# Layered graph network with propagation, attention and staged diffusion over eight graphs

A Trainium2 kernel in raw Bass, and a series of changes to it. Each change is traced through the code, then its result is given.

The first phase is a software pipeline over eight graphs: iteration t works on batches t - 1 to t + 3 at once, with a rolled middle given by `LOOP_FROM` and `LOOP_TO` and unrolled ends. The tensor engine fills two shared PSUM banks, `side_bank`, in the fixed order of `SIDE_ORDER`; `take` waits on `side_free`, and the scalar and vector engines read each bank after `side_full` and give it back. Attention tiles pass through `tm`, `tr`, `pt_hi` and `pt_lo`, counted by `scored`, `p_tr`, `p_hi` and `p_lo`. The second phase handles two groups of four graphs through a four-slot `ring` of PSUM banks, with `ring_free` raised by the vector engine and `ring_full` by the tensor engine. Operands are split into high and low parts, so a product of two split operands is three matmuls.

## The inputs

The reference program's inputs, by name, type and shape:

~~~text
x: float32 [8, 1024, 128]
adj: float32 [1024, 1024]
L0_gnn_W: float32 [128, 128]
L0_gnn_b: float32 [128]
L1_gnn_w: float32 [128, 128]
L1_gnn_a_src: float32 [128]
L1_gnn_a_dst: float32 [128]
L2_gnn_g_w: float32 [257]
L2_gnn_g_b: float32 []
L2_gnn_weight: float32 [128, 128]
L2_gnn_bias: float32 [128]
L3_gnn_weight_1: float32 [128, 128, 7]
~~~

## The kernel

This version passes the check below. Parts that the changes do not touch are left out, as marked.

~~~python
import concourse.bass as bass
from concourse import mybir
from contextlib import ExitStack
B, N, C = 8, 1024, 128
P = 128
T = N // P
HALF = N // 2
HT = T // 2
PAIRS = T // 2
EPS = 1e-5
SLOPE = 0.2
MASKED = -3.0e38
KDIM = 7
GROUP = 4
STAGES = 3
SIDE_STEPS = [("hT0", 1), ("hT1", 1), ("h1_0", 1), ("h1_1", 1), ("L0p0", 2),
              ("BT0", -1), ("BT1", -1), ("L0p1", 2), ("D0", 1), ("D1", 1),
              ("L0w0", 2), ("L0w1", 2), ("L2p0", -1), ("L2p1", -1), ("L2w0", -1), ("L2w1", -1)]
OFFSET = dict(SIDE_STEPS)
PROLOGUE = [("L0p0", 0), ("L0p1", 0), ("L0w0", 0), ("L0w1", 0),
            ("hT0", 0), ("hT1", 0), ("h1_0", 0), ("h1_1", 0), ("D0", 0), ("D1", 0),
            ("L0p0", 1), ("L0p1", 1), ("L0w0", 1), ("L0w1", 1)]
SIDE_ORDER = PROLOGUE + [(s, t + o) for t in range(B + 1) for s, o in SIDE_STEPS if 0 <= t + o < B]
SIDE_INDEX = {}
for _n, _key in enumerate(SIDE_ORDER):
    SIDE_INDEX.setdefault(_key, _n)
LOOP_FROM, LOOP_TO = 2, 5
def known(v):
    return isinstance(v, int)
def exists(b):
    return not known(b) or 0 <= b < B
def side(step, b):
    if known(b):
        return SIDE_INDEX[step, b] % 2, SIDE_INDEX[step, b] // 2
    first = OFFSET[step] + LOOP_FROM
    n = SIDE_INDEX[step, first]
    assert all(SIDE_INDEX[step, first + k] == n + k * len(SIDE_STEPS) for k in range(LOOP_TO - LOOP_FROM))
    return n % 2, (b - first) * (len(SIDE_STEPS) // 2) + n // 2
def wait(eng, sem, value):
    if not known(value) or value > 0:
        eng.wait_ge(sem, value)
def build(nc, x, adj, W0, b0, w1, a_src, a_dst, g_w, g_b, W2, bias2, W3, out):
    f32, f32r, bf16 = mybir.dt.float32, mybir.dt.float32r, mybir.dt.bfloat16
    ALU, ACT = mybir.AluOpType, mybir.ActivationFunctionType
    ctx = ExitStack()
    with ctx:
        x1_dram = nc.dram_tensor("x1_scratch", (B, P, N), f32, kind="Internal").ap()
        x3_dram = nc.dram_tensor("x3_scratch", (B, P, N), f32, kind="Internal").ap()
        def sem(name):
            return ctx.enter_context(nc.semaphore(name))
        def keep(name, shape, dt=f32):
            return ctx.enter_context(nc.sbuf_tensor(name, shape, dt))
        at_hi = keep("at_hi", [P, T, N], f32r)
        at_lo = keep("at_lo", [P, T, N], f32r)
        ident = keep("ident", [P, P])
        neg_half = keep("neg_half", [P, T])
        phase1 = ExitStack()
        def sb(name, shape, dt=f32):
            return phase1.enter_context(nc.sbuf_tensor(name, shape, dt))
        with ExitStack() as setup:
            a_nat = setup.enter_context(nc.sbuf_tensor("a_nat", [P, T, N], f32))
# ... lines 62 to 77 left out
        h1_lo = sb("h1_lo", [P, N], f32r)
        ot_hi = sb("ot_hi", [P, N], f32r)
        ot_lo = sb("ot_lo", [P, N], f32r)
        avt = sb("avt", [P, N])
        w0t_hi = sb("w0t_hi", [P, C], f32r)
# ... lines 83 to 88 left out
        w2r_hi = sb("w2r_hi", [P, C], f32r)
        w2r_lo = sb("w2r_lo", [P, C], f32r)
        ident_r = sb("ident_r", [P, P], f32r)
        b0_row = sb("b0_row", [P, C])
        bias2_row = sb("bias2_row", [P, C])
        gw_row = sb("gw_row", [P, 2 * C + 1])
        gb_col = sb("gb_col", [P, 1])
        hw_row = sb("hw_row", [P, 2, C])
        c_row = sb("c_row", [P, C])
        wait_cell = sb("wait_cell", [P, 4])
        junk = sb("junk", [P, 2, C])
        dm = sb("dm", [P, T])
        s_col = sb("s_col", [P, T])
        b1 = sb("b1", [P, T])
        b2 = sb("b2", [P, T])
        ct = sb("ct", [P, 5, T])
        slopes = sb("slopes", [P, T])
        rsum = sb("rsum", [P, T])
        rinv = sb("rinv", [P, T])
# ... lines 108 to 121 left out
        def sb2(name, shape, dt=f32):
            return phase2.enter_context(nc.sbuf_tensor(name, shape, dt))
        xg = sb2("xg", [P, GROUP, T, C])
        v = [sb2(f"v{k}", [P, T, GROUP, C]) for k in (2, 1)]
        uu_hi = [sb2(f"uu_hi{k}", [P, T, GROUP * C], f32r) for k in range(2)]
        uu_lo = [sb2(f"uu_lo{k}", [P, T, GROUP * C], f32r) for k in range(2)]
        h3 = sb2("h3", [P, T, C])
        ht_hi = sb2("ht_hi", [P, N], f32r)
# ... lines 130 to 139 left out
        tr = [ctx.enter_context(nc.psum_tensor(f"tr{k}", [P, N], f32)) for k in range(2)]
        pv_bank = ctx.enter_context(nc.psum_tensor("pv_bank", [P, HALF], f32))
        misc = ctx.enter_context(nc.psum_tensor("misc", [P, HALF], f32))
        side_bank = [ctx.enter_context(nc.psum_tensor(f"side{k}", [P, HALF], f32)) for k in range(2)]
# ... lines 144 to 168 left out
        def filled(step, b):
            k, n = side(step, b)
            return side_full[k], n + 1
        def drained(step, b):
            k, n = side(step, b)
            return side_free[k], n + 1
        LN_STEPS = [11, 10, 10]
        PAIR_STEPS = 7
        COEF_STEPS = PAIR_STEPS * PAIRS
# ... lines 178 to 210 left out
        V_STEPS = GROUP * T
        S_STEPS = STAGES * T
        RING_STEPS = V_STEPS + S_STEPS
        block = ctx.enter_context(nc.Block())
        @block.sync
        def _(sp):
            sp.dma_start(xc[:, :, :], x[0].rearrange("(k p) c -> p k c", p=P)).then_inc(x_in, 16)
            for k in range(4):
                sp.dma_start(a_nat[:, 2 * k:2 * k + 2, :],
                             adj[2 * k * P:(2 * k + 2) * P, :].rearrange("(k p) n -> p k n", p=P)
                             ).then_inc(adj_in[k], 16)
            def load_x(b):
                wait(sp, *drained("L0w1", b - 1))
                sp.dma_start(xc[:, :, :], x[b:b + 1].rearrange("o (k p) c -> p (o k) c", p=P)
                             if known(b) else
                             x[bass.ds(b, 1)].rearrange("o (k p) c -> p (o k) c", p=P)).then_inc(x_in, 16)
            def one(dram, b):
                return (dram[b:b + 1] if known(b) else dram[bass.ds(b, 1)]).rearrange("o p n -> p (o n)")
            def store_x1(b):
                wait(sp, *drained("L0w1", b))
                sp.dma_start(one(x1_dram, b), xa[:, :, :].rearrange("p k c -> p (k c)")).then_inc(x1_stored, 16)
            def load_x1(b):
                wait(sp, x3_stored, 16 * b)
                wait(sp, x1_stored, 16 * (b + 1))
                sp.dma_start(xb[:, :, :].rearrange("p k c -> p (k c)"), one(x1_dram, b)).then_inc(x1_loaded, 16)
            def store_x3(b):
                wait(sp, *drained("L2w1", b))
                sp.dma_start(one(x3_dram, b), xb[:, :, :].rearrange("p k c -> p (k c)")).then_inc(x3_stored, 16)
            def iteration(t):
                if exists(t + 2):
                    store_x1(t + 2)
                if exists(t + 3):
                    load_x(t + 3)
                if exists(t - 1):
                    store_x3(t - 1)
                if exists(t):
                    load_x1(t)
# ... lines 248 to 250 left out
            load_x(2)
            for t in range(0, LOOP_FROM):
                iteration(t)
            with sp.Fori(LOOP_FROM, LOOP_TO) as t:
                iteration(t)
            for t in range(LOOP_TO, B + 1):
                iteration(t)
            sp.wait_ge(x3_stored, 16 * B)
            sp.dma_start(w3_raw[:, :, :], W3).then_inc(w3_in, 16)
            with sp.Fori(0, B // GROUP) as g:
                sp.wait_ge(out_stored, g * (16 * T))
                for b in range(GROUP):
                    sp.dma_start(xg[:, b].rearrange("p k c -> p (k c)"),
                                 x3_dram[bass.ds(g * GROUP + b, 1)].rearrange("o p n -> p (o n)")
                                 ).then_inc(xg_in[b], 16)
                for i in range(T):
                    sp.wait_ge(stage_sum, g * S_STEPS + 2 * T + i + 1)
                    sp.dma_start(out[bass.ds(g * GROUP, GROUP), i * P:(i + 1) * P, :].rearrange("b p c -> p b c"),
                                 xg[:, :, i, :]).then_inc(out_stored, 16)
            sp.wait_ge(out_stored, (B // GROUP) * 16 * T)
        @block.gpsimd
        def _(pool):
# ... lines 273 to 284 left out
            def coefficients(L, b):
                wait(pool, h_ready[L], b)
                norm_coefficients(pool, st[L], lt[L], rstd[L][:, :], nb[L][:, :], stats[L], b + 1,
                                  ln_step[L], LN_STEPS[L] * b, d_col[:, :] if L == 0 else None)
# ... lines 289 to 294 left out
            def bias_xc(b):
                wait(pool, h_ready[0], b + 1)
                nc.gpsimd.tensor_tensor(xc[:, :, :], xc[:, :, :],
                                        b0_row[:, :].unsqueeze(1).broadcast_to([P, T, C]),
                                        ALU.add).then_inc(xc_biased, 1)
            def h1_low(b):
                wait(pool, h1_hi_done, b + 1)
                nc.gpsimd.tensor_tensor(h1_lo[:, :], h1s[:, :], h1_hi[:, :].bitcast(f32),
                                        ALU.subtract).then_inc(h1_lo_done, 1)
            def pair_coefficients(b, p):
# ... lines 305 to 310 left out
                wait(pool, coef_step, base)
                nc.gpsimd.tensor_tensor(t0, s_col[:, cols], dm[:, cols], ALU.add).then_inc(coef_step, 1)
                pool.wait_ge(coef_step, base + 1)
                nc.gpsimd.tensor_tensor(t2, t0, slopes[:, cols], ALU.mult).then_inc(coef_step, 1)
                nc.gpsimd.tensor_scalar(t1, t0, 0.0, 1.0 - SLOPE, ALU.max, ALU.mult).then_inc(coef_step, 1)
                pool.wait_ge(coef_step, base + 3)
                nc.gpsimd.tensor_tensor(m, t1, t2, ALU.add).then_inc(coef_step, 1)
                nc.gpsimd.tensor_tensor(t3, s_col[:, cols], slopes[:, cols], ALU.mult).then_inc(coef_step, 1)
                pool.wait_ge(coef_step, base + 5)
                nc.gpsimd.tensor_tensor(b1[:, cols], s_col[:, cols], m, ALU.subtract).then_inc(coef_step, 1)
                nc.gpsimd.tensor_tensor(b2[:, cols], t3, m, ALU.subtract).then_inc(coef_step, 1)
            def u2_low(b):
                wait(pool, u2_hi, b + 1)
                nc.gpsimd.tensor_tensor(u_lo[:, :], hn[:, :, :].rearrange("p k c -> p (k c)"),
                                        u_hi[:, :].bitcast(f32), ALU.subtract).then_inc(u2_lo, 1)
# ... lines 326 to 335 left out
            def iteration(t):
                if exists(t):
                    h1_low(t)
                    pair_coefficients(t, 2)
                if exists(t + 2):
                    g_low(t + 2)
                    bias_xc(t + 2)
                if exists(t - 1):
                    coefficients(2, t - 1)
                if exists(t):
                    pair_coefficients(t, 3)
                if exists(t - 1):
                    u2_low(t - 1)
                if exists(t + 1):
                    pair_coefficients(t + 1, 0)
                if exists(t + 2):
                    coefficients(1, t + 2)
                if exists(t - 1):
                    bias_xb(t - 1)
                if exists(t + 3):
                    coefficients(0, t + 3)
                if exists(t + 1):
                    pair_coefficients(t + 1, 1)
# ... lines 359 to 376 left out
            with pool.Fori(0, B // GROUP) as g:
                for b in range(GROUP):
                    gb = g * GROUP + b
                    pool.wait_ge(h3_ready, gb)
                    norm_coefficients(pool, st3, lt3, rstd3[:, :], nb3[:, :], stats3, gb + 1,
                                      ln3_step, gb * 10, None)
        @block.scalar
        def _(act):
# ... lines 385 to 431 left out
            def split_h1(b):
                wait(act, pv_done, PAIRS * b)
                wait(act, *drained("h1_1", b))
                nc.scalar.activation(h1_hi[:, :], h1s[:, :], ACT.Copy).then_inc(h1_hi_done, 1)
# ... lines 436 to 459 left out
            def evacuate_av(b, h):
                wait(act, pv_done, PAIRS * b + 2 * h + 2)
                nc.scalar.activation(avt[:, h * HALF:(h + 1) * HALF], pv_bank[:, :],
                                     ACT.Copy).then_inc(av_read, 1)
# ... lines 464 to 468 left out
            def iteration(t):
                if exists(t - 1):
                    pt_high(t - 1, 3)
                if exists(t + 1):
                    evacuate_hi("hT", 0, t + 1, u_hi, t_hi)
                    evacuate_hi("hT", 1, t + 1, u_hi, t_hi)
                if exists(t):
                    exp_pair(t, 1)
                    split_h1(t)
                if exists(t + 1):
                    stage_h1(t + 1)
                if exists(t - 1):
                    evacuate_av(t - 1, 1)
                if exists(t):
                    pt_high(t, 0)
                if exists(t + 2):
                    evacuate_hi("L0p", 0, t + 2, ot_hi, o0_hi)
                if exists(t):
                    exp_pair(t, 2)
                if exists(t + 2):
                    evacuate_hi("L0p", 1, t + 2, ot_hi, o0_hi)
                if exists(t):
                    pt_high(t, 1)
                if exists(t - 1):
                    apply_norm(2, t - 1)
                if exists(t + 1):
                    spread_d(t + 1)
                if exists(t):
                    exp_pair(t, 3)
                if exists(t):
                    evacuate_av(t, 0)
                    pt_high(t, 2)
                if exists(t - 1):
                    evacuate_hi("L2p", 0, t - 1, ot_hi, o2_hi)
                if exists(t + 2):
                    apply_norm(1, t + 2)
                if exists(t + 1):
                    exp_pair(t + 1, 0)
                if exists(t - 1):
                    evacuate_hi("L2p", 1, t - 1, ot_hi, o2_hi)
                    spread_hw(t - 1)
                if exists(t + 3):
                    apply_norm(0, t + 3)
# ... lines 512 to 532 left out
            with act.Fori(0, B // GROUP) as g:
                for b in range(GROUP):
                    gb = g * GROUP + b
                    act.wait_ge(ln3_step, (gb + 1) * 10)
                    act.wait_ge(ht_full, 2 * gb)
                    for k in range(T):
                        last = nc.scalar.activation(h3[:, k, :], xg[:, b, k, :], ACT.Relu,
                                                    bias=nb3[:, k:k + 1], scale=rstd3[:, k:k + 1])
                    last.then_inc(h3_ready, 1)
                    for h in range(2):
                        act.wait_ge(ht_full, 2 * gb + h + 1)
                        act.wait_ge(ring_full, g * RING_STEPS + b * T)
                        nc.scalar.activation(ht_hi[:, h * HALF:(h + 1) * HALF], side_bank[h][:, :],
                                             ACT.Copy).then_inc(ht_hi_done, 1)
                    for i in range(T):
                        n = b * T + i
                        act.wait_ge(ring_full, g * RING_STEPS + n + 1)
                        nc.scalar.activation(uu_hi[0][:, i, b * C:(b + 1) * C], ring[n % 4][:, 0:C],
                                             ACT.Copy).then_inc(v_hi, 1)
                        nc.scalar.activation(v[0][:, i, b, :], ring[n % 4][:, C:2 * C], ACT.Copy)
                        nc.scalar.activation(v[1][:, i, b, :], ring[n % 4][:, 2 * C:3 * C],
                                             ACT.Copy).then_inc(v_copied, 1)
                for s in range(STAGES - 1):
                    for i in range(T):
                        act.wait_ge(stage_sum, g * S_STEPS + s * T + i + 1)
                        nc.scalar.activation(uu_hi[(s + 1) % 2][:, i, :],
                                             v[s][:, i, :, :].rearrange("p b c -> p (b c)"),
                                             ACT.Copy).then_inc(stage_hi, 1)
        @block.vector
        def _(dve):
# ... lines 563 to 565 left out
            def w_step(ins):
                steps[0] += 1
                ins.then_inc(w_ready_dve, 1)
# ... lines 569 to 584 left out
            w_step(nc.vector.tensor_tensor(w2r_lo[:, :], w_stage[:, 4, :], w2r_hi[:, :].bitcast(f32), ALU.subtract))
            def norm_stats(L, b):
                if L == 0:
                    wait(dve, x_in, 16 * (b + 1))
                elif L == 1:
                    wait(dve, *drained("L0w1", b))
                else:
                    wait(dve, *drained("BT1", b))
                wait(dve, ln_step[L], LN_STEPS[L] * b)
                src = [xc, xa, xb][L]
                for k in range(T):
                    last = nc.vector.bn_stats(st[L][:, k, :], src[:, k, :])
                last.then_inc(stats[L], 1)
            norm_stats(0, 0)
            for i in range(T):
# ... lines 600 to 603 left out
                nc.vector.tensor_tensor(at_lo[:, :, i * P:(i + 1) * P],
                                        tr[i % 2][:, :].rearrange("p (k i) -> p k i", i=P),
                                        at_hi[:, :, i * P:(i + 1) * P].bitcast(f32),
                                        ALU.subtract).then_inc(at_lo_done, 1)
            dve.wait_ge(w_ready_dve, steps[0])
# ... lines 609 to 611 left out
            def split_g(b):
                wait(dve, h_ready[0], b + 1)
                if exists(b - 1):
                    wait(dve, *filled("L0p1", b - 1))
                nc.vector.tensor_copy(g_hi[:, :, :], hn[:, :, :]).then_inc(g_hi_done, 1)
            def evacuate_lo(step, h, b, hi, lo, hi_done):
                k, n = side(f"{step}{h}", b)
                dve.wait_ge(hi_done, 2 * b + h + 1)
                cols = slice(h * HALF, (h + 1) * HALF)
                nc.vector.tensor_tensor(lo[:, cols], side_bank[k][:, :], hi[:, cols].bitcast(f32),
                                        ALU.subtract).then_inc(side_free[k], 1)
            def residual0(b, h):
# ... lines 624 to 626 left out
                if exists(b - 1):
                    wait(dve, *filled("hT1", b - 1))
                for q in range(HT):
                    i = h * HT + q
                    last = nc.vector.scalar_tensor_tensor(out=xa[:, i, :], in0=side_bank[k][:, q * P:(q + 1) * P],
                                                          scalar=d_col[:, i:i + 1], in1=xc[:, i, :],
                                                          op0=ALU.mult, op1=ALU.add)
                last.then_inc(side_free[k], 1)
            def score_pair(b, p):
                for a in range(2):
                    n, i = T * b + 2 * p + a, 2 * p + a
                    wait(dve, *drained("D1", b))
                    wait(dve, p_tr, n - 3)
                    nc.vector.memset(wait_cell[:, i % 4:i % 4 + 1], 0.0)
                    nc.vector.tensor_tensor_reduce(tm[:, i % 4, :], mask[:, i, :], d_row[:, :], 1.0, -3.4e38,
                                                   ALU.add, ALU.max, dm[:, i:i + 1]).then_inc(scored, 1)
            def max_pair(b, p):
                if p == 0:
                    wait(dve, rinv_done, b)
                for a in range(2):
                    n, i = T * b + 2 * p + a, 2 * p + a
                    dve.wait_ge(exps, n + 1)
                    nc.vector.scalar_tensor_tensor(out=tm[:, i % 4, :], in0=tm[:, i % 4, :], scalar=1.0,
                                                   in1=e2[:, a, :], op0=ALU.mult, op1=ALU.max,
                                                   accum_out=rsum[:, i:i + 1]).then_inc(p_max, 1)
            def pt_low(b, p):
                for a in range(2):
                    dve.wait_ge(p_hi, T * b + 2 * p + a + 1)
                    cols = slice(a * P, (a + 1) * P)
                    nc.vector.tensor_tensor(pt_lo[:, p % 2, :, cols],
                                            tr[a][:, :].rearrange("p (k i) -> p k i", i=P),
                                            pt_hi[:, p % 2, :, cols].bitcast(f32),
                                            ALU.subtract).then_inc(p_lo, 1)
            def copy_s(b):
                wait(dve, s_full, b + 1)
                wait(dve, coef_step, COEF_STEPS * b)
                nc.vector.tensor_copy(s_col[:, :], misc[:, 0:2 * T].rearrange("p (k w) -> p k w", w=2)[:, :, 0]
                                      ).then_inc(s_ready, 1)
            def invert_sums(b):
                wait(dve, p_max, T * (b + 1))
                if exists(b - 1):
                    wait(dve, *drained("BT1", b - 1))
                nc.vector.reciprocal(rinv[:, :], rsum[:, :]).then_inc(rinv_done, 1)
            def residual1(b, h):
                k, n = side(f"BT{h}", b)
                dve.wait_ge(side_full[k], n + 1)
                wait(dve, x1_loaded, 16 * (b + 1))
                wait(dve, rinv_done, b + 1)
                for q in range(HT):
                    i = h * HT + q
                    last = nc.vector.scalar_tensor_tensor(out=xb[:, i, :], in0=side_bank[k][:, q * P:(q + 1) * P],
                                                          scalar=rinv[:, i:i + 1], in1=xb[:, i, :],
                                                          op0=ALU.mult, op1=ALU.add)
                last.then_inc(side_free[k], 1)
            def split_u2(b):
                wait(dve, h_ready[2], b + 1)
                wait(dve, *filled("D1", min(b + 2, B - 1) if known(b) else b + 2))
                nc.vector.tensor_copy(u_hi[:, :], hn[:, :, :].rearrange("p k c -> p (k c)")).then_inc(u2_hi, 1)
# ... lines 685 to 699 left out
            def combine_moments(b):
                wait(dve, moments_done, b + 1)
                wait(dve, hw_full, b)
                nc.vector.tensor_copy(hg[:, 0:2], misc[:, 0:2]).then_inc(hg_step, 1)
                dve.wait_ge(hg_step, 2 * b + 1)
                nc.vector.scalar_tensor_tensor(out=hg[:, 2:3], in0=hg[:, 0:1], scalar=gb_col[:, 0:1],
                                               in1=hg[:, 1:2], op0=ALU.mult, op1=ALU.add).then_inc(hg_step, 1)
# ... lines 707 to 713 left out
            def residual2(b, h):
                k, n = side(f"L2w{h}", b)
                dve.wait_ge(side_full[k], n + 1)
                wait(dve, hw_added, b + 1)
                rows = xb[:, h * HT:(h + 1) * HT, :].rearrange("p k c -> p (k c)")
                nc.vector.tensor_tensor(rows, side_bank[k][:, :], rows, ALU.add).then_inc(side_free[k], 1)
            def iteration(t):
                if exists(t):
                    max_pair(t, 0)
                if exists(t - 1):
                    pt_low(t - 1, 3)
                if exists(t + 1):
                    evacuate_lo("hT", 0, t + 1, u_hi, u_lo, t_hi)
                    evacuate_lo("hT", 1, t + 1, u_hi, u_lo, t_hi)
                if exists(t):
                    score_pair(t, 2)
                    max_pair(t, 1)
                    pt_low(t, 0)
                if exists(t - 1):
                    residual1(t - 1, 0)
                if exists(t + 2):
                    evacuate_lo("L0p", 0, t + 2, ot_hi, ot_lo, o0_hi)
                if exists(t - 1):
                    residual1(t - 1, 1)
                    norm_stats(2, t - 1)
                if exists(t):
                    score_pair(t, 3)
                    max_pair(t, 2)
                    pt_low(t, 1)
                if exists(t + 2):
                    evacuate_lo("L0p", 1, t + 2, ot_hi, ot_lo, o0_hi)
                if exists(t + 1):
                    copy_s(t + 1)
                if exists(t - 1):
                    split_u2(t - 1)
                    node_scores(t - 1)
                if exists(t + 2):
                    residual0(t + 2, 0)
                    residual0(t + 2, 1)
                if exists(t + 1):
                    score_pair(t + 1, 0)
                if exists(t):
                    max_pair(t, 3)
                    pt_low(t, 2)
                    invert_sums(t)
                if exists(t + 2):
                    norm_stats(1, t + 2)
                if exists(t - 1):
                    combine_moments(t - 1)
                    evacuate_lo("L2p", 0, t - 1, ot_hi, ot_lo, o2_hi)
                if exists(t + 1):
                    score_pair(t + 1, 1)
                if exists(t - 1):
                    evacuate_lo("L2p", 1, t - 1, ot_hi, ot_lo, o2_hi)
                if exists(t + 3):
                    norm_stats(0, t + 3)
                if exists(t - 1):
                    add_hw(t - 1)
                    residual2(t - 1, 0)
                    residual2(t - 1, 1)
                if exists(t + 3):
                    split_g(t + 3)
            split_g(0)
            evacuate_lo("L0p", 0, 0, ot_hi, ot_lo, o0_hi)
            evacuate_lo("L0p", 1, 0, ot_hi, ot_lo, o0_hi)
            residual0(0, 0)
            residual0(0, 1)
            norm_stats(1, 0)
            norm_stats(0, 1)
            evacuate_lo("hT", 0, 0, u_hi, u_lo, t_hi)
            evacuate_lo("hT", 1, 0, u_hi, u_lo, t_hi)
            copy_s(0)
            score_pair(0, 0)
            score_pair(0, 1)
            split_g(1)
            evacuate_lo("L0p", 0, 1, ot_hi, ot_lo, o0_hi)
            evacuate_lo("L0p", 1, 1, ot_hi, ot_lo, o0_hi)
            residual0(1, 0)
            residual0(1, 1)
            norm_stats(1, 1)
            norm_stats(0, 2)
            split_g(2)
            for t in range(0, LOOP_FROM):
                iteration(t)
            with dve.Fori(LOOP_FROM, LOOP_TO) as t:
# ... lines 799 to 811 left out
            dve.wait_ge(w3_step, 6)
            nc.vector.memset(lt3[:, 7, 0:1], 0.0).then_inc(ring_free, 4)
            def stats_of(g, b):
                gb = g * GROUP + b
                dve.wait_ge(xg_in[b], g * 16 + 16)
                dve.wait_ge(ln3_step, gb * 10)
                for k in range(T):
                    last = nc.vector.bn_stats(st3[:, k, :], xg[:, b, k, :])
                last.then_inc(stats3, 1)
            with dve.Fori(0, B // GROUP) as g:
                stats_of(g, 0)
                for b in range(GROUP):
                    gb = g * GROUP + b
                    for h in range(2):
                        cols = slice(h * HALF, (h + 1) * HALF)
                        dve.wait_ge(ht_hi_done, 2 * gb + h + 1)
                        nc.vector.tensor_tensor(ht_lo[:, cols], side_bank[h][:, :], ht_hi[:, cols].bitcast(f32),
                                                ALU.subtract).then_inc(ht_lo_done, 1)
                    if b + 1 < GROUP:
                        stats_of(g, b + 1)
                    for i in range(T):
                        n = b * T + i
                        dve.wait_ge(v_copied, g * V_STEPS + n + 1)
                        nc.vector.tensor_tensor(uu_lo[0][:, i, b * C:(b + 1) * C], ring[n % 4][:, 0:C],
                                                uu_hi[0][:, i, b * C:(b + 1) * C].bitcast(f32),
                                                ALU.subtract).then_inc(v_read, 1)
                        dve.wait_ge(h3_ready, gb + 1)
                        nc.vector.tensor_tensor(xg[:, b, i, :], ring[n % 4][:, 3 * C:4 * C], xg[:, b, i, :],
                                                ALU.add).then_inc(ring_free, 1)
                for s in range(STAGES):
                    for i in range(T):
                        n = V_STEPS + s * T + i
                        dve.wait_ge(ring_full, g * RING_STEPS + n + 1)
                        if s < STAGES - 1:
                            nc.vector.tensor_tensor(v[s][:, i, :, :].rearrange("p b c -> p (b c)"), ring[n % 4][:, :],
                                                    v[s][:, i, :, :].rearrange("p b c -> p (b c)"),
                                                    ALU.add).then_inc(stage_sum, 1)
                            dve.wait_ge(stage_hi, g * (2 * T) + s * T + i + 1)
                            nc.vector.tensor_tensor(uu_lo[(s + 1) % 2][:, i, :],
                                                    v[s][:, i, :, :].rearrange("p b c -> p (b c)"),
                                                    uu_hi[(s + 1) % 2][:, i, :].bitcast(f32),
                                                    ALU.subtract).then_inc(stage_lo, 1)
                            dve.wait_ge(stage_lo, g * (2 * T) + s * T + i + 1)
                            nc.vector.memset(lt3[:, 7, 0:1], 0.0).then_inc(ring_free, 1)
                        else:
                            nc.vector.tensor_tensor(xg[:, :, i, :],
                                                    ring[n % 4][:, :].rearrange("p (b c) -> p b c", c=C),
                                                    xg[:, :, i, :], ALU.add).then_inc(stage_sum, 1)
                            dve.wait_ge(stage_sum, g * S_STEPS + s * T + i + 1)
                            nc.vector.memset(lt3[:, 7, 0:1], 0.0).then_inc(ring_free, 1)
        @block.tensor
        def _(pe):
            def turn(dst, src):
                return nc.tensor.transpose(dst, src, ident[:, :])
            pe.wait_ge(ident_done, 2)
            for i in range(T):
# ... lines 868 to 875 left out
            pe.wait_ge(w_ready, 1)
            pe.wait_ge(at_lo_done, T)
            def take(step, b):
                k, n = side(step, b)
                wait(pe, side_free[k], n)
                return side_bank[k], side_full[k]
            def propagate(bank, hi, lo, h, plus_identity):
                cols = slice(h * HALF, (h + 1) * HALF)
                for j in range(T):
                    nc.tensor.matmul(bank[:, :], hi(j), at_lo[:, j, cols], start=(j == 0), stop=False,
                                     skip_group_check=True)
                    if plus_identity and j // HT == h:
                        own = bank[:, (j % HT) * P:(j % HT + 1) * P]
                        for w in (hi, lo):
                            nc.tensor.matmul(own, w(j), ident_r[:, :], start=False, stop=False,
                                             skip_group_check=True)
                    nc.tensor.matmul(bank[:, :], hi(j), at_hi[:, j, cols], start=False, stop=False,
                                     skip_group_check=True)
                    last = nc.tensor.matmul(bank[:, :], lo(j), at_hi[:, j, cols], start=False,
                                            stop=(j == T - 1), skip_group_check=True)
                return last
            def tiles_of(tensor):
                return lambda j: tensor[:, j, :]
            def blocks_of(tensor):
                return lambda j: tensor[:, j * P:(j + 1) * P]
            def product(dst, l_hi, l_lo, r_hi, r_lo):
                nc.tensor.matmul(dst, l_hi, r_lo, start=True, stop=False)
                nc.tensor.matmul(dst, l_hi, r_hi, start=False, stop=False)
                return nc.tensor.matmul(dst, l_lo, r_hi, start=False, stop=True)
            def l0_propagate(b, h):
                wait(pe, g_lo_done, b + 1)
                bank, full = take(f"L0p{h}", b)
                propagate(bank, tiles_of(g_hi), tiles_of(g_lo), h, True).then_inc(full, 1)
            def rows_out(step, prop, b, h, r_hi, r_lo):
                wait(pe, *drained(f"{prop}{h}", b))
                bank, full = take(f"{step}{h}", b)
                for q in range(HT):
                    block_ = slice((h * HT + q) * P, (h * HT + q + 1) * P)
                    last = product(bank[:, q * P:(q + 1) * P], ot_hi[:, block_], ot_lo[:, block_], r_hi, r_lo)
                last.then_inc(full, 1)
            def l1_turn(b):
                wait(pe, h_ready[1], b + 1)
                for h in range(2):
                    bank, full = take(f"hT{h}", b)
                    for q in range(HT):
                        last = turn(bank[:, q * P:(q + 1) * P], xa[:, h * HT + q, :])
                    last.then_inc(full, 1)
            def l1_project(b):
                wait(pe, hw_read, b - 2)
                for h in range(2):
                    wait(pe, *drained(f"hT{h}", b))
                    bank, full = take(f"h1_{h}", b)
                    for q in range(HT):
                        i = h * HT + q
                        hi, lo = u_hi[:, i * P:(i + 1) * P], u_lo[:, i * P:(i + 1) * P]
# ... lines 931 to 934 left out
            def l1_rows(b):
                for h in range(2):
                    cols = slice(h * HALF, (h + 1) * HALF)
                    bank, full = take(f"D{h}", b)
                    product(bank[:, :], wa_hi[:, 1:2].broadcast_to([P, P]), wa_lo[:, 1:2].broadcast_to([P, P]),
                            u_hi[:, cols], u_lo[:, cols]).then_inc(full, 1)
            def turn_p(b, p):
                for a in range(2):
# ... lines 943 to 978 left out
            def l2_propagate(b, h):
                bank, full = take(f"L2p{h}", b)
                propagate(bank, blocks_of(u_hi), blocks_of(u_lo), h, False).then_inc(full, 1)
            def l2_rows(b):
                wait(pe, hg_step, 2 * b + 2)
                nc.tensor.matmul(misc[:, C:2 * C], hg[:, 0:1].broadcast_to([P, P]), w2[:, :], start=True, stop=True)
                nc.tensor.matmul(misc[:, 2 * C:3 * C], hg[:, 2:3].broadcast_to([P, P]), w2[:, :],
                                 start=True, stop=True).then_inc(hw_full, 1)
            def iteration(t):
                if exists(t + 1):
                    l1_turn(t + 1)
                if exists(t):
                    turn_p(t, 0)
                if exists(t - 1):
                    attend(t - 1, 3)
                if exists(t + 1):
                    l1_project(t + 1)
                if exists(t + 2):
                    l0_propagate(t + 2, 0)
                if exists(t):
                    turn_p(t, 1)
                if exists(t - 1):
                    turn_back(t - 1, 0)
                    turn_back(t - 1, 1)
                if exists(t):
                    attend(t, 0)
                if exists(t + 2):
                    l0_propagate(t + 2, 1)
                if exists(t + 1):
                    l1_rows(t + 1)
                if exists(t):
                    turn_p(t, 2)
                    attend(t, 1)
                if exists(t + 2):
                    rows_out("L0w", "L0p", t + 2, 0, w0t_hi[:, :], w0t_lo[:, :])
                    rows_out("L0w", "L0p", t + 2, 1, w0t_hi[:, :], w0t_lo[:, :])
                if exists(t - 1):
                    l2_moments(t - 1)
                    l2_propagate(t - 1, 0)
                if exists(t):
                    turn_p(t, 3)
                    attend(t, 2)
                if exists(t - 1):
                    l2_propagate(t - 1, 1)
                    l2_rows(t - 1)
                    rows_out("L2w", "L2p", t - 1, 0, w2r_hi[:, :], w2r_lo[:, :])
                    rows_out("L2w", "L2p", t - 1, 1, w2r_hi[:, :], w2r_lo[:, :])
            l0_propagate(0, 0)
            l0_propagate(0, 1)
            rows_out("L0w", "L0p", 0, 0, w0t_hi[:, :], w0t_lo[:, :])
            rows_out("L0w", "L0p", 0, 1, w0t_hi[:, :], w0t_lo[:, :])
            l1_turn(0)
            l1_project(0)
            l1_rows(0)
            l0_propagate(1, 0)
            l0_propagate(1, 1)
            rows_out("L0w", "L0p", 1, 0, w0t_hi[:, :], w0t_lo[:, :])
            rows_out("L0w", "L0p", 1, 1, w0t_hi[:, :], w0t_lo[:, :])
            for t in range(0, LOOP_FROM):
                iteration(t)
            with pe.Fori(LOOP_FROM, LOOP_TO) as t:
                iteration(t)
            for t in range(LOOP_TO, B + 1):
                iteration(t)
            pe.wait_ge(w3_step, 6)
            with pe.Fori(0, B // GROUP) as g:
                for b in range(GROUP):
                    gb = g * GROUP + b
                    pe.wait_ge(h3_ready, gb + 1)
                    pe.wait_ge(ht_lo_done, 2 * gb)
                    for h in range(2):
                        for q in range(HT):
                            last = turn(side_bank[h][:, q * P:(q + 1) * P], h3[:, h * HT + q, :])
                        last.then_inc(ht_full, 1)
                    for i in range(T):
                        n = b * T + i
                        pe.wait_ge(ht_lo_done, 2 * gb + i // HT + 1)
                        pe.wait_ge(ring_free, g * RING_STEPS + n + 1)
                        product(ring[n % 4][:, :], ht_hi[:, i * P:(i + 1) * P], ht_lo[:, i * P:(i + 1) * P],
                                w3_hi[:, :], w3_lo[:, :]).then_inc(ring_full, 1)
                for s in range(STAGES):
                    hi, lo = uu_hi[s % 2], uu_lo[s % 2]
                    for i in range(T):
                        n = V_STEPS + s * T + i
                        rows = slice(i * P, (i + 1) * P)
                        pe.wait_ge(ring_free, g * RING_STEPS + n + 1)
                        for j in range(T):
                            if i == 0 and s == 0 and j == 0:
                                pe.wait_ge(v_read, g * V_STEPS + V_STEPS)
                            if i == 0 and s > 0:
                                pe.wait_ge(stage_lo, g * (2 * T) + (s - 1) * T + j + 1)
                            for w, m in ((at_lo, hi), (at_hi, hi), (at_hi, lo)):
                                last = nc.tensor.matmul(ring[n % 4][:, :], w[:, j, rows], m[:, j, :],
                                                        start=(j == 0 and w is at_lo),
                                                        stop=(j == T - 1 and m is lo))
                        last.then_inc(ring_full, 1)
_INS = ["x", "adj", "L0_gnn_W", "L0_gnn_b", "L1_gnn_w", "L1_gnn_a_src", "L1_gnn_a_dst", "L2_gnn_g_w",
        "L2_gnn_g_b", "L2_gnn_weight", "L2_gnn_bias", "L3_gnn_weight_1"]
def kernel(**inputs):
    import numpy as _np
    import concourse.bacc as _bacc
    from concourse import mybir as _mybir
    from concourse.bass_utils import run_bass_kernel_spmd as _run
    nc = _bacc.Bacc("TRN2", target_bir_lowering=False, num_devices=1)
    arrays, args = {}, []
    for name in _INS:
# ... lines 1085 to 1088 left out
        args.append(nc.dram_tensor(f"in_{name}", a.shape, _mybir.dt.from_np(a.dtype), kind="ExternalInput").ap())
    args.append(nc.dram_tensor("out_0", (B, N, C), _mybir.dt.float32, kind="ExternalOutput").ap())
# ... lines 1091 to 1094 left out
~~~

## The check

Each version is built for the chip and then run in the instruction-level simulator with its race detector on. The run must end, and the outputs must be finite and agree with the reference within bounds. A version can fail by a data race (a PSUM bank conflict among them), a semaphore race, a deadlock, NaN or inf, wrong values, a read of memory that it has not written, or a refusal by the build. The simulator fills memory that was never written with NaN and refuses most reads of bytes that still belong to an earlier tile.

## Change 1, to the kernel above

~~~diff
--- before.py
+++ after.py
@@ -24,7 +24,7 @@
 SIDE_INDEX = {}
 for _n, _key in enumerate(SIDE_ORDER):
     SIDE_INDEX.setdefault(_key, _n)
-LOOP_FROM, LOOP_TO = 2, 5
+LOOP_FROM, LOOP_TO = 1, 5
 def known(v):
     return isinstance(v, int)
 def exists(b):
@@ -831,11 +831,11 @@
                         stats_of(g, b + 1)
                     for i in range(T):
                         n = b * T + i
-                        dve.wait_ge(v_copied, g * V_STEPS + n + 1)
+                        wait(dve, v_copied, g * V_STEPS + n + 1)
                         nc.vector.tensor_tensor(uu_lo[0][:, i, b * C:(b + 1) * C], ring[n % 4][:, 0:C],
                                                 uu_hi[0][:, i, b * C:(b + 1) * C].bitcast(f32),
                                                 ALU.subtract).then_inc(v_read, 1)
-                        dve.wait_ge(h3_ready, gb + 1)
+                        wait(dve, h3_ready, gb + 1)
                         nc.vector.tensor_tensor(xg[:, b, i, :], ring[n % 4][:, 3 * C:4 * C], xg[:, b, i, :],
                                                 ALU.add).then_inc(ring_free, 1)
                 for s in range(STAGES):
~~~

The change starts the rolled loop at iteration 1 and routes the vector engine's `v_copied` and `h3_ready` waits in the last phase through the helper `wait`. Two things are to be checked: whether `SIDE_INDEX` is evenly spaced for every step over iterations 1 to 4, as `side` asserts, and whether `wait` issues the same `wait_ge` for values built from the loop variable `g`.

`PROLOGUE` has 14 entries, and t = 0 adds 10 because the six steps with offset -1 do not exist there. All 16 exist for t = 1 to 4, starting at 24, 40, 56 and 72. Each step's index grows by 16, so its bank stays and its count grows by 8, as the assertion demands.

Two printed callers ask one batch below `first` at t = 1. `score_pair(1, 2)` gets `side_free[1]` >= 9 for `D1` where the table has 11, but `score_pair(1, 0)` in iteration 0 waited for 11 on that engine. `split_h1(1)` gets 6 for `h1_1` where the table has 9. Its `pv_done` >= 4 needs `attend(0, 3)`, which follows `l1_turn(2)` on the tensor queue, and `take` there waits for 12 on the same bank. No order is lost.

`wait` skips only a known value that is not positive. `g * V_STEPS + n + 1` and `gb + 1` contain the `Fori` variable, so `known` is False and the same `wait_ge` is issued. The `ring` read still follows `v_copied`, and the write of `xg` still follows `h3_ready`.

Verdict: it passes the check.

Result: the version passed the check.

## Change 2, to the kernel above

~~~diff
--- before.py
+++ after.py
@@ -257,8 +257,8 @@
                 iteration(t)
             sp.wait_ge(x3_stored, 16 * B)
             sp.dma_start(w3_raw[:, :, :], W3).then_inc(w3_in, 16)
-            with sp.Fori(0, B // GROUP) as g:
-                sp.wait_ge(out_stored, g * (16 * T))
+            for g in range(B // GROUP):
+                wait(sp, out_stored, g * (16 * T))
                 for b in range(GROUP):
                     sp.dma_start(xg[:, b].rearrange("p k c -> p (k c)"),
                                  x3_dram[bass.ds(g * GROUP + b, 1)].rearrange("o p n -> p (o n)")
~~~

The change replaces the sync engine's last `Fori` over `g` with a Python loop and issues its `out_stored` wait through the helper `wait`. Two things are to be checked: whether `bass.ds` with integer starts selects the same slices of `x3_dram` and `out`, and whether reloads of `xg` still wait for the previous group's stores when the zero-valued `out_stored` wait is omitted.

With g = 0, 1 and b = 0 to 3, `bass.ds(g * GROUP + b, 1)` starts at planes 0 to 7 of `x3_dram`, and `bass.ds(g * GROUP, GROUP)` covers batches 0-3 and then 4-7 of `out`. These are the starts the register loop computed. Each trip issues 4 loads and 8 stores, so each `xg_in[b]` ends at 32 and `out_stored` at 256, the value of the closing wait. The `stage_sum` thresholds are 17 to 24, then 41 to 48, as S_STEPS = 24 gives. The slices and counts agree.

At g = 0 the `out_stored` threshold is 0, which orders nothing, and `x3_stored` >= 128 still stands ahead of the loads. At g = 1 the value is the integer 128, so `wait` issues `wait_ge`. Group 0 makes 8 stores of 16 each, so 128 means every store has finished reading `xg`.

Each store itself waited for the `stage_sum` of the vector add that last writes `xg[:, :, i, :]`. The scalar reads of `xg` ended at `h3_ready`, which the vector engine awaits before its first add to each batch. The reload overwrites nothing still in use.

Verdict: it passes the check.

Result: the version passed the check.

## Change 3, to the kernel above

~~~diff
--- before.py
+++ after.py
@@ -24,7 +24,7 @@
 SIDE_INDEX = {}
 for _n, _key in enumerate(SIDE_ORDER):
     SIDE_INDEX.setdefault(_key, _n)
-LOOP_FROM, LOOP_TO = 2, 5
+LOOP_FROM, LOOP_TO = 1, 5
 def known(v):
     return isinstance(v, int)
 def exists(b):
@@ -754,7 +754,6 @@
                     score_pair(t + 1, 0)
                 if exists(t):
                     max_pair(t, 3)
-                    pt_low(t, 2)
                     invert_sums(t)
                 if exists(t + 2):
                     norm_stats(1, t + 2)
~~~

The change starts the rolled loop at iteration 1 and removes the call of `pt_low(t, 2)` from the vector `iteration`. Two things are to be checked: whether `side` and the symbolic waits hold for an iteration 1 that runs inside `Fori`, and whether `p_lo` and the third pair's half of `pt_lo` are still supplied as `turn_p` and `attend` require.

Iterations 1 to 4 own indices from 24, 40, 56 and 72, all 16 steps each, so `side` keeps banks and counts for its asserted steps. `score_pair(1, 2)` gets 9 for `D1` where the table has 11, but `score_pair(1, 0)` waited for 11 earlier on that engine. A symbolic wait for 0 is met at once. The loop start is harmless.

The calls left are `pt_low(t, 0)`, `pt_low(t, 1)` and `pt_low(t - 1, 3)`: six `p_lo` increments per batch for T = 8 tiles. In iteration 0 `p_lo` stops at 4, and pair 2 is never written to `pt_lo`. `tr[0]` and `tr[1]` carry every pair, and the one printed signal that a pair has been read is `.then_inc(p_lo, 1)`. Pair 3, turned by `turn_p(0, 3)`, needs the fifth increment to have `tr[0]`.

The vector queue next reaches `score_pair(1, 1)`. Tile n = 10 reuses `tm` slot 2, so it waits for `p_tr` >= 7, the turning of tile 6, first of pair 3. The next `p_lo` increment is `pt_low(0, 3)` in iteration 1, behind that wait. The tensor engine waits for `p_lo` and the vector engine for `p_tr`: a closed circle.

Verdict: it deadlocks.

Result: the version deadlocked.

~~~text
DeadlockException: Deadlock detected!
simulate(): machine quiescent with 24 timeline(s) still parked — deadlock:
  core 0 I-1351: parked on SemWait { wait: SyncWait { sync_type: semaphore, id: 127, ant_name: Some("ln_step0"), wait_mode: sem_ge_imm, wait_value: Some(44), wait_reg: None }, receive_overhead_ns: 4 }
  core 0 I-2501: parked on SemWait { wait: SyncWait { sync_type: semaphore, id: 148, ant_name: Some("p_tr"), wait_mode: sem_ge_imm, wait_value: Some(7), wait_reg: None }, receive_overhead_ns: 7 }
  core 0 I-2502: parked on DeviceAcquire { device: Engine { engine: DVE, component: WAIT_STAGE }, role: OTHER, parts: DeviceParts { mask: 65535, mode: 0 } }
  core 0 I-2504: parked on DeviceAcquire { device: Engine { engine: DVE, component: WAIT_STAGE }, role: OTHER, parts: DeviceParts { mask: 65535, mode: 0 } }
[cut]
~~~

## Change 4, to the kernel above

~~~diff
--- before.py
+++ after.py
@@ -24,7 +24,7 @@
 SIDE_INDEX = {}
 for _n, _key in enumerate(SIDE_ORDER):
     SIDE_INDEX.setdefault(_key, _n)
-LOOP_FROM, LOOP_TO = 2, 5
+LOOP_FROM, LOOP_TO = 1, 5
 def known(v):
     return isinstance(v, int)
 def exists(b):
@@ -95,7 +95,7 @@
         gb_col = sb("gb_col", [P, 1])
         hw_row = sb("hw_row", [P, 2, C])
         c_row = sb("c_row", [P, C])
-        wait_cell = sb("wait_cell", [P, 4])
+        wait_cell = sb("wait_cell", [P, 1])
         junk = sb("junk", [P, 2, C])
         dm = sb("dm", [P, T])
         s_col = sb("s_col", [P, T])
@@ -637,7 +637,7 @@
                     n, i = T * b + 2 * p + a, 2 * p + a
                     wait(dve, *drained("D1", b))
                     wait(dve, p_tr, n - 3)
-                    nc.vector.memset(wait_cell[:, i % 4:i % 4 + 1], 0.0)
+                    nc.vector.memset(wait_cell[:, :], 0.0)
                     nc.vector.tensor_tensor_reduce(tm[:, i % 4, :], mask[:, i, :], d_row[:, :], 1.0, -3.4e38,
                                                    ALU.add, ALU.max, dm[:, i:i + 1]).then_inc(scored, 1)
             def max_pair(b, p):
@@ -720,28 +720,29 @@
             def iteration(t):
                 if exists(t):
                     max_pair(t, 0)
-                if exists(t - 1):
-                    pt_low(t - 1, 3)
                 if exists(t + 1):
                     evacuate_lo("hT", 0, t + 1, u_hi, u_lo, t_hi)
                     evacuate_lo("hT", 1, t + 1, u_hi, u_lo, t_hi)
+                if exists(t - 1):
+                    pt_low(t - 1, 3)
                 if exists(t):
                     score_pair(t, 2)
                     max_pair(t, 1)
-                    pt_low(t, 0)
                 if exists(t - 1):
                     residual1(t - 1, 0)
-                if exists(t + 2):
-                    evacuate_lo("L0p", 0, t + 2, ot_hi, ot_lo, o0_hi)
-                if exists(t - 1):
                     residual1(t - 1, 1)
                     norm_stats(2, t - 1)
                 if exists(t):
+                    pt_low(t, 0)
+                if exists(t + 2):
+                    evacuate_lo("L0p", 0, t + 2, ot_hi, ot_lo, o0_hi)
+                if exists(t):
                     score_pair(t, 3)
                     max_pair(t, 2)
+                if exists(t + 2):
+                    evacuate_lo("L0p", 1, t + 2, ot_hi, ot_lo, o0_hi)
+                if exists(t):
                     pt_low(t, 1)
-                if exists(t + 2):
-                    evacuate_lo("L0p", 1, t + 2, ot_hi, ot_lo, o0_hi)
                 if exists(t + 1):
                     copy_s(t + 1)
                 if exists(t - 1):
@@ -754,13 +755,14 @@
                     score_pair(t + 1, 0)
                 if exists(t):
                     max_pair(t, 3)
-                    pt_low(t, 2)
                     invert_sums(t)
                 if exists(t + 2):
                     norm_stats(1, t + 2)
                 if exists(t - 1):
                     combine_moments(t - 1)
                     evacuate_lo("L2p", 0, t - 1, ot_hi, ot_lo, o2_hi)
+                if exists(t):
+                    pt_low(t, 2)
                 if exists(t + 1):
                     score_pair(t + 1, 1)
                 if exists(t - 1):
@@ -882,17 +884,15 @@
             def propagate(bank, hi, lo, h, plus_identity):
                 cols = slice(h * HALF, (h + 1) * HALF)
                 for j in range(T):
-                    nc.tensor.matmul(bank[:, :], hi(j), at_lo[:, j, cols], start=(j == 0), stop=False,
-                                     skip_group_check=True)
+                    for w, m in ((hi, at_lo), (hi, at_hi), (lo, at_hi)):
+                        last = nc.tensor.matmul(bank[:, :], w(j), m[:, j, cols],
+                                                start=(j == 0 and w is hi and m is at_lo),
+                                                stop=(j == T - 1 and w is lo), skip_group_check=True)
                     if plus_identity and j // HT == h:
                         own = bank[:, (j % HT) * P:(j % HT + 1) * P]
                         for w in (hi, lo):
                             nc.tensor.matmul(own, w(j), ident_r[:, :], start=False, stop=False,
                                              skip_group_check=True)
-                    nc.tensor.matmul(bank[:, :], hi(j), at_hi[:, j, cols], start=False, stop=False,
-                                     skip_group_check=True)
-                    last = nc.tensor.matmul(bank[:, :], lo(j), at_hi[:, j, cols], start=False,
-                                            stop=(j == T - 1), skip_group_check=True)
                 return last
             def tiles_of(tensor):
                 return lambda j: tensor[:, j, :]
~~~

The change rolls iteration 1 into the loop, shrinks `wait_cell` to one column, reorders the vector `iteration`, and issues `propagate`'s identity matmuls after each `j`'s three products. Two things are to be checked: whether the matmul `propagate` returns is the last write to `bank` before `side_full` rises, and whether `residual1(t - 1, 1)` can complete before `L0p0` is drained.

For h = 1 the identity branch fires at j = 4 to 7. At j = 7 the three products come first and `last` is the third; then two identity matmuls write `own`, columns 384 to 511 of the same bank. `l0_propagate` hangs the `side_full` increment on `last`. By the Trainium skill (PSUM — Partial Sum Buffer) matmuls complete in program order and an attached increment fires on its own instruction's completion. So `side_full` rises with two writes outstanding.

`L0p1` of batch 0 is index 1, the first fill of bank 1. At `side_full[1]` >= 1 the scalar engine's `evacuate_hi` for `L0p1` may read `side_bank[1]` while the tensor engine still writes it, with nothing between them. For h = 0 the branch ends at j = 3, so that half is sound.

`residual1(0, 1)` at t = 1 needs `BT1`, index 30, which `take` admits at `side_free[0]` >= 15; that drain is the `L0p0` evacuation now behind it. This circle is a second fault, and the unordered `wait_cell` memsets of `score_pair(0, 0)` are a third. Both lie after the evacuation of batch 0's `L0p1`, so the bank conflict is met first.

Verdict: it fails with a data race.

Result: the version failed with a data race.

~~~text
PsumBankConflict: PSUM bank conflict (core 0): Activation READ(side1) and the earlier PE WRITE(side1) both use PSUM bank 7, partitions 0-31, and nothing orders them: the earlier instruction is PE instruction #129 and engine Activation is only synchronized with PE instructions through #127. Two engines may not access one 2048-byte PSUM bank within the same 32-partition quadrant at the same time, reads included and whether or not their bytes overlap (here partitions 0-127 on PE and 0-127 on Activation): the bank is one single-ported RAM per partition and the hardware does not arbitrate. On trn2 the NEFF runs to completion and NRT reports TRAINIUM_NC_ERROR_TYPE_PSUM_COLLISION (NRT_EXEC_COMPLETED_WITH_ERR, code 1004), a colliding read can return corrupted data and a colliding Activation or DVE write is mostly dropped; measured for every pairing of a PE write, an Activation read or write and a DVE read or write in one block, clean across quadrants and across banks. Order the two with a semaphore wait, or put them on different banks. (neuron-cc's scheduler fences such pairs, in a pass concourse does not run; Tile serializes the accesses to each PSUM bank.)
[cut]
~~~

## Change 5, to the kernel above

~~~diff
--- before.py
+++ after.py
@@ -24,7 +24,7 @@
 SIDE_INDEX = {}
 for _n, _key in enumerate(SIDE_ORDER):
     SIDE_INDEX.setdefault(_key, _n)
-LOOP_FROM, LOOP_TO = 2, 5
+LOOP_FROM, LOOP_TO = 1, 5
 def known(v):
     return isinstance(v, int)
 def exists(b):
@@ -95,7 +95,7 @@
         gb_col = sb("gb_col", [P, 1])
         hw_row = sb("hw_row", [P, 2, C])
         c_row = sb("c_row", [P, C])
-        wait_cell = sb("wait_cell", [P, 4])
+        wait_cell = sb("wait_cell", [P, 1])
         junk = sb("junk", [P, 2, C])
         dm = sb("dm", [P, T])
         s_col = sb("s_col", [P, T])
@@ -637,7 +637,7 @@
                     n, i = T * b + 2 * p + a, 2 * p + a
                     wait(dve, *drained("D1", b))
                     wait(dve, p_tr, n - 3)
-                    nc.vector.memset(wait_cell[:, i % 4:i % 4 + 1], 0.0)
+                    nc.vector.memset(wait_cell[:, :], 0.0)
                     nc.vector.tensor_tensor_reduce(tm[:, i % 4, :], mask[:, i, :], d_row[:, :], 1.0, -3.4e38,
                                                    ALU.add, ALU.max, dm[:, i:i + 1]).then_inc(scored, 1)
             def max_pair(b, p):
@@ -720,28 +720,29 @@
             def iteration(t):
                 if exists(t):
                     max_pair(t, 0)
-                if exists(t - 1):
-                    pt_low(t - 1, 3)
                 if exists(t + 1):
                     evacuate_lo("hT", 0, t + 1, u_hi, u_lo, t_hi)
                     evacuate_lo("hT", 1, t + 1, u_hi, u_lo, t_hi)
+                if exists(t - 1):
+                    pt_low(t - 1, 3)
                 if exists(t):
                     score_pair(t, 2)
                     max_pair(t, 1)
-                    pt_low(t, 0)
                 if exists(t - 1):
                     residual1(t - 1, 0)
-                if exists(t + 2):
-                    evacuate_lo("L0p", 0, t + 2, ot_hi, ot_lo, o0_hi)
-                if exists(t - 1):
                     residual1(t - 1, 1)
                     norm_stats(2, t - 1)
                 if exists(t):
+                    pt_low(t, 0)
+                if exists(t + 2):
+                    evacuate_lo("L0p", 0, t + 2, ot_hi, ot_lo, o0_hi)
+                if exists(t):
                     score_pair(t, 3)
                     max_pair(t, 2)
+                if exists(t + 2):
+                    evacuate_lo("L0p", 1, t + 2, ot_hi, ot_lo, o0_hi)
+                if exists(t):
                     pt_low(t, 1)
-                if exists(t + 2):
-                    evacuate_lo("L0p", 1, t + 2, ot_hi, ot_lo, o0_hi)
                 if exists(t + 1):
                     copy_s(t + 1)
                 if exists(t - 1):
@@ -754,13 +755,14 @@
                     score_pair(t + 1, 0)
                 if exists(t):
                     max_pair(t, 3)
-                    pt_low(t, 2)
                     invert_sums(t)
                 if exists(t + 2):
                     norm_stats(1, t + 2)
                 if exists(t - 1):
                     combine_moments(t - 1)
                     evacuate_lo("L2p", 0, t - 1, ot_hi, ot_lo, o2_hi)
+                if exists(t):
+                    pt_low(t, 2)
                 if exists(t + 1):
                     score_pair(t + 1, 1)
                 if exists(t - 1):
~~~

The change rolls iteration 1 into the loop, shrinks `wait_cell` to one column, and reorders `pt_low`, `residual1` and the `hT` and `L0p` evacuations in the vector `iteration`. Two things are to be checked: whether successive `memset` writes to the single `wait_cell` column are ordered, and whether `BT0` and `BT1` can be filled before `pt_low(t, 0)` and the `L0p0` evacuation run.

`score_pair` writes the single `wait_cell` column on each pass, and the memset carries no increment. In the vector prologue `score_pair(0, 0)` handles tiles 0 and 1. Both passes wait for `drained("D1", 0)`: index 9, bank 1, `side_free[1]` >= 5, so the second wait adds nothing. `n - 3` is -3 and then -2, for which `wait` issues no instruction. Tile 0's reduction raises `scored`, but no printed vector line waits for it.

The second memset therefore rewrites the column with no semaphore after the first: a write-write race. Both store 0.0 and no printed line reads `wait_cell`, so on a chip this alone would do no harm; the detector's rule is broken.

At t = 1 `L0p0` of batch 3 and `BT1` of batch 0 have indices 28 and 30, both bank 0. `take` needs `side_free[0]` >= 15 for `BT1`, and that drain now stands behind `residual1(0, 1)`, which waits for `side_full[0]` >= 16. `BT0` is cut off too: `turn_back(0, 0)` follows `turn_p(1, 1)`, whose `tr` banks `pt_low(1, 0)` has yet to read. This circle is a second fault, in iteration 1; the memsets come earlier.

Verdict: it fails with a data race.

Result: the version failed with a data race.

~~~text
RaceCondition: Single-core race (core 0)
WRITE(wait_cell) without proper synchronization with prior op WRITE(wait_cell) which is DVE instruction #70, but this WRITE is only synchronized with DVE instructions through #68.
Prior Instruction I-2359 : DVE Memset wait:S[side_free1]>=5 out=[dt.float32@wait_cell_set:[[1, 128], [1, 1]]] mode=Const constant=0 
Current Instruction I-2362 : DVE Memset wait:S[side_free1]>=5 out=[dt.float32@wait_cell_set:[[1, 128], [1, 1]]] mode=Const constant=0 
~~~
